# A change to a kernel

A Trainium2 kernel in Tile for eight cores. Each change is traced through the code before it is run; then its result is given, and at the end why.

## The inputs

From the reference program:

~~~python
kernel_name = 'mk_cond_seq_d2_seqx_r8_b1f871'
~~~

The reference program's inputs, by name, type and shape, before any split over the cores:

~~~text
x: bfloat16 [2, 512, 128]
cond_1024: bfloat16 [2, 128]
L0_cond_norm1_w: bfloat16 [128]
L0_cond_film1_w: bfloat16 [128, 256]
L0_cond_film1_b: bfloat16 [256]
L0_cond_q_w: bfloat16 [128, 128]
L0_cond_q_b: bfloat16 [128]
L0_cond_k_w: bfloat16 [128, 128]
L0_cond_k_b: bfloat16 [128]
L0_cond_v_w: bfloat16 [128, 128]
L0_cond_v_b: bfloat16 [128]
L0_cond_proj_w: bfloat16 [128, 128]
L0_cond_proj_b: bfloat16 [128]
L0_cond_norm2_w: bfloat16 [128]
L0_cond_film2_w: bfloat16 [128, 256]
L0_cond_film2_b: bfloat16 [256]
L0_cond_mlp_w1: bfloat16 [128, 512]
L0_cond_mlp_b1: bfloat16 [512]
L0_cond_mlp_w2: bfloat16 [512, 128]
L0_cond_mlp_b2: bfloat16 [128]
L1_cond_W_ada: bfloat16 [128, 128]
L1_cond_b_ada: bfloat16 [128]
L1_cond_ln1_g: bfloat16 [128]
L1_cond_ln1_b: bfloat16 [128]
L1_cond_Wqkv: bfloat16 [3072, 128]
L1_cond_qn_g: bfloat16 [64]
L1_cond_qn_b: bfloat16 [64]
L1_cond_kn_g: bfloat16 [64]
L1_cond_kn_b: bfloat16 [64]
L1_cond_Wout: bfloat16 [128, 1024]
L1_cond_mlp_g: bfloat16 [128]
L1_cond_mlp_b: bfloat16 [128]
L1_cond_Wgate: bfloat16 [8, 128]
L1_cond_fc1s: bfloat16 [8, 512, 128]
L1_cond_b1s: bfloat16 [8, 512]
L1_cond_fc2s: bfloat16 [8, 128, 512]
L1_cond_b2s: bfloat16 [8, 128]
~~~

## The kernel

This version passes the check below.

~~~python
import contextlib
from concourse import mybir
import concourse.bass as bass
from concourse.masks import make_identity
F32 = mybir.dt.float32
F16 = mybir.dt.float16
BF = mybir.dt.bfloat16
AF = mybir.ActivationFunctionType
ALU = mybir.AluOpType
AX = mybir.AxisListType
ENG = mybir.EngineType
GROUPS = [list(range(8))]
NLE = "natural_log_exp_and_others"
SAFE = 72.0
def input_shard_spec():
    return {
        "x": ("core_a", None, None),
        "cond_1024": ("core_a", None),
        "L1_cond_Wout": (None, ("core_b", "hbm")),
        "L1_cond_fc1s": (("core_a", "core_b", "hbm"), None, None),
        "L1_cond_fc2s": (("core_a", "core_b", "hbm"), None, None),
    }
def all_gather(tc, every, mine):
    with tc.collective(replica_groups=GROUPS, shared_outs=[every[:]], sems=1) as cc:
        (recv,) = cc.sems
        inc = cc.remote_dma_broadcast_einops(every[:], mine[:], remote_sem=recv, repeat="R p f -> S p R f")
        cc.wait_inc(recv, inc, acquire=[every[:]])
def all_to_all(tc, got, give):
    with tc.collective(replica_groups=GROUPS, shared_outs=[got[:]], sems=1) as cc:
        (recv,) = cc.sems
        inc = cc.remote_dma_broadcast_einops(got[:], give[:], remote_sem=recv, rearrange="R P S F -> S P R F")
        cc.wait_inc(recv, inc, acquire=[got[:]])
def kernel(tc, ins, outs):
    with tc.manual_schedule(engines={ENG.Activation, ENG.PE, ENG.DVE}):
        body(tc, ins, outs)
def body(tc, ins, outs):
    nc = tc.nc
    out = outs[0]
    I0 = lambda n: ins["L0_cond_" + n]
    I1 = lambda n: ins["L1_cond_" + n]
    V, S, T, G, SP = nc.vector, nc.scalar, nc.tensor, nc.gpsimd, nc.sync
    r1 = lambda ap, n=1: ap.rearrange("(a d) -> a d", a=n)
    with contextlib.ExitStack() as stack:
        sb = stack.enter_context(tc.sbuf_pool(name="sb", bufs=1))
        pw = stack.enter_context(tc.psum_pool(name="pw", bufs=1))
        def tl(shape, dt, name):
            return sb.tile(shape, dt, name=name)
        def scratch(shape, dt=F32):
            return pw.tile(list(shape), dt, name="w", tag="w", bufs=1)
        S.preload_act_table_set(NLE)
        wz = tl([128, 512], BF, "wz")
        V.memset(wz[:], 0.0)
        def warm(n, cols=512, alloc=scratch):
            w = alloc([128, 512])
            for _ in range(n):
                T.matmul(w[:, 0:cols], lhsT=wz[:, 0:128], rhs=wz[:, 0:cols], start=True, stop=True)
        ld = lambda o, i: SP.dma_start(out=o, in_=i)
        lg = lambda o, i: G.dma_start(out=o, in_=i)
        xall = tl([128, 4, 128], BF, "xall")
        vA = tl([4, 128], BF, "vA")
        vB0 = tl([2, 128], BF, "vB0")
        vB = tl([7, 128], BF, "vB")
        vC = tl([8, 128], BF, "vC")
        f1w = tl([128, 256], BF, "f1w")
        f2w = tl([128, 256], BF, "f2w")
        qkvw = tl([128, 3, 128], BF, "qkvw")
        projw = tl([128, 128], BF, "projw")
        projb = tl([1, 128], BF, "projb")
        w1b = tl([128, 512], BF, "w1b")
        w2b = tl([128, 4, 128], BF, "w2b")
        mlpb2 = tl([1, 128], BF, "mlpb2")
        fc1 = tl([128, 4, 128], BF, "fc1")
        fc2 = tl([128, 512], BF, "fc2")
        wq3 = tl([128, 3, 2, 128], BF, "wq3")
        wout = tl([128, 2, 128], BF, "wout")
        wada = tl([128, 128], BF, "wada")
        wgate = tl([8, 128], BF, "wgate")
        b1t = tl([128, 8, 128], BF, "b1t")
        b1r = tl([128, 128], BF, "b1r")
        b2row = tl([128, 1024], BF, "b2row")
        idf = tl([128, 128], F32, "idf")
        make_identity(nc, idf[:])
        ld(xall[:], ins["x"][0].rearrange("(p b) d -> p b d", b=4))
        lg(vA[3:4, :], ins["cond_1024"][:, :])
        ld(f1w[:], I0("film1_w")[:, :])
        ld(vA[0:1, :], r1(I0("norm1_w")))
        ld(vA[1:3, :], r1(I0("film1_b"), 2))
        ld(qkvw[:, 0, :], I0("q_w")[:, :])
        ld(qkvw[:, 1, :], I0("k_w")[:, :])
        lg(vB0[0:1, :], r1(I0("q_b")))
        lg(vB0[1:2, :], r1(I0("v_b")))
        ld(qkvw[:, 2, :], I0("v_w")[:, :])
        ld(projw[:], I0("proj_w")[:, :])
        lg(projb[:], r1(I0("proj_b")))
        ld(fc1[:], I1("fc1s")[0].rearrange("(c p) d -> p c d", p=128))
        ld(fc2[:], I1("fc2s")[0])
        ld(f2w[:], I0("film2_w")[:, :])
        ld(w1b[:], I0("mlp_w1")[:, :])
        lg(vB[0:1, :], r1(I0("norm2_w")))
        lg(vB[1:3, :], r1(I0("film2_b"), 2))
        lg(vB[3:7, :], r1(I0("mlp_b1"), 4))
        ld(w2b[:], I0("mlp_w2").rearrange("(c p) d -> p c d", p=128))
        lg(mlpb2[:], r1(I0("mlp_b2")))
        pid = SP.partition_id()
        grp = SP.snap(pid % 4)
        pv = V.partition_id()
        vgrp = V.snap(pv % 4)
        vb4 = nc.s_assert_within(V.snap((pv >> 2) * 4), 0, 4)
        pp = T.partition_id()
        pb4 = nc.s_assert_within(T.snap((pp >> 2) * 4), 0, 4)
        for c in range(3):
            ld(
                wq3[:, c, :, :],
                I1("Wqkv")[bass.ds(grp * 256 + c * 1024, 256), :].rearrange("(j p) d -> p j d", p=128),
            )
        lg(vC[0:1, :], r1(I1("b_ada")))
        lg(vC[1:2, :], r1(I1("ln1_g")))
        lg(vC[2:3, :], r1(I1("ln1_b")))
        ld(wout[:], I1("Wout")[:, :].rearrange("d (j p) -> d j p", j=2))
        ld(wada[:], I1("W_ada")[:, :])
        ld(wgate[:], I1("Wgate")[:, :])
        for i, n in enumerate(["qn_g", "qn_b", "kn_g"]):
            (lg if i == 0 else ld)(
                vC[3 + i : 4 + i, :].rearrange("a (r d) -> a r d", r=2),
                r1(I1(n)).unsqueeze(1).broadcast_to([1, 2, 64]),
            )
        ld(vC[6:7, :], r1(I1("mlp_g")))
        ld(vC[7:8, :], r1(I1("mlp_b")))
        G.memset(b1t[:], 0.0)
        G.memset(b2row[:], 0.0)
        ld(b1t[0:4], I1("b1s").rearrange("e (c p) -> c e p", c=4))
        for o, e in ((32, 3), (64, 6)):
            ld(b1r[o : o + 4, :], I1("b1s")[e].rearrange("(c p) -> c p", c=4))
        ld(b2row[0:1, :], I1("b2s").rearrange("(a e) d -> a (e d)", a=1))
        eps6 = tl([128, 1], F32, "eps6")
        V.memset(eps6[:], 1e-6)
        eps5 = tl([128, 1], F32, "eps5")
        V.memset(eps5[:], 1e-5)
        onesr = tl([1, 128], BF, "onesr")
        V.memset(onesr[:], 1.0)
        onesc = tl([128, 1], BF, "onesc")
        V.memset(onesc[:], 1.0)
        blk2 = tl([128, 2], F16, "blk2")
        V.memset(blk2[:], 0.0)
        V.memset(blk2[0:64, 0:1], 1.0)
        V.memset(blk2[64:128, 1:2], 1.0)
        idb = tl([128, 128], BF, "idb")
        V.tensor_copy(idb[:], idf[:])
        idh = tl([128, 128], F16, "idh")
        ind4 = tl([128, 4, 128], BF, "ind4")
        vp = tl([128, 4, 4, 64], F16, "vp")
        give = tl([128, 8, 136], F16, "give")
        row0 = tl([128, 128], BF, "row0")
        G.memset(row0[:], 0.0)
        G.memset(row0[0:1, :], 1.0)
        onesq = tl([128, 128], BF, "onesq")
        G.memset(onesq[:], 1.0)
        onesc2 = tl([128, 1], BF, "onesc2")
        G.memset(onesc2[:], 0.5)
        G.tensor_copy(idh[:], idf[:])
        G.memset(ind4[:], 0.0)
        for o in (0, 32, 64):
            G.tensor_copy(ind4[o : o + 4], idb[o : o + 4, o : o + 4].unsqueeze(2).broadcast_to([4, 4, 128]))
        def rsqrt(dst, src, scale, eps):
            S.activation(dst, src, AF.Ln, scale=scale, bias=eps[0 : dst.shape[0], :])
            S.activation(dst, dst, AF.Exp, scale=-0.5)
        x1 = tl([128, 128], F32, "x1")
        mine = tl([128, 128], F16, "mine")
        every = tl([128, 8, 128], F16, "every")
        eT = tl([128, 1024], BF, "eT")
        eW = tl([128, 8, 1024], BF, "eW")
        wqk = tl([128, 4, 128], F16, "wqk")
        wvh = tl([128, 2, 128], F16, "wvh")
        qg = tl([128, 2], F32, "qg")
        waT = tl([128, 136], F32, "waT")
        x1T = tl([128, 128], F32, "x1T")
        with tc.psum_pool(name="ps0", bufs=1) as ps0:
            def pt(shape=(128, 512), dt=F32):
                return ps0.tile(list(shape), dt, name="p", tag="p", bufs=7)
            warm(3)
            ss = tl([128, 5], F32, "ss")
            rs = tl([128, 5], F32, "rs")
            sqj = tl([128, 5, 128], F32, "sqj")
            xo = xall[:, bass.ds(vgrp, 1), :].rearrange("p a d -> p (a d)")
            V.scalar_tensor_tensor(sqj[:, 4, :], xo, 1.0, xo, op0=ALU.mult, op1=ALU.mult, accum_out=ss[:, 4:5])
            rsqrt(rs[:, 4:5], ss[:, 4:5], 1.0 / 128, eps6)
            xT = tl([128, 4, 128], F32, "xT")
            xtp = pt([128, 4, 128], BF)
            for b in range(4):
                T.transpose(xtp[:, b, :], xall[:, b, :], idb[:])
            for b in range(4):
                if b < 2:
                    S.activation(sqj[:, b, :], xall[:, b, :], AF.Square, accum_out=ss[:, b : b + 1])
                else:
                    V.scalar_tensor_tensor(
                        sqj[:, b, :], xall[:, b, :], 1.0, xall[:, b, :], op0=ALU.mult, op1=ALU.mult,
                        accum_out=ss[:, b : b + 1],
                    )
            rsqrt(rs[:, 0:4], ss[:, 0:4], 1.0 / 128, eps6)
            xn0 = tl([128, 128], F32, "xn0")
            V.tensor_scalar(xn0[:], xo, rs[:, 4:5], None, op0=ALU.mult)
            V.tensor_copy(xT[:], xtp[:])
            def columns(rows, n, name):
                p = pt([128, 16], BF)
                T.transpose(p[:, 0:n], rows[:], idb[0:n, 0:n])
                c = tl([128, n], F32, name)
                V.tensor_copy(c[:], p[:, 0:n])
                return c, p
            AB = tl([128, 4], F32, "AB")
            def film(j, w, nw, fb):
                fps = pt([128, 2])
                T.matmul(fps[:, 0:1], lhsT=w[:, 0:128], rhs=condb[:], start=True, stop=True)
                T.matmul(fps[:, 1:2], lhsT=w[:, 128:256], rhs=condb[:], start=True, stop=True)
                V.tensor_tensor(AB[:, 2 * j : 2 * j + 2], fps[:], fb, op=ALU.add)
                V.tensor_scalar(
                    AB[:, 2 * j : 2 * j + 1], AB[:, 2 * j : 2 * j + 1], 1.0, nw, op0=ALU.add, op1=ALU.mult
                )
            warm(4, 256)
            pA = pt([128, 16], BF)
            T.transpose(pA[:, 0:4], vA[:], idb[0:4, 0:4])
            condb = tl([128, 1], BF, "condb")
            V.tensor_copy(condb[:], pA[:, 3:4])
            cA = tl([128, 4], F32, "cA")
            V.tensor_copy(cA[:], pA[:, 0:4])
            hop = pt([128, 128])
            T.transpose(hop[:], xn0[:], idf[:])
            wps = pt([128, 2, 128], BF)
            for i in range(2):
                T.transpose(wps[:, i, :], qkvw[:, i, :], idb[:])
            wT = tl([128, 2, 128], BF, "wT")
            V.tensor_copy(wT[:], wps[:])
            pB0 = pt([128, 16], BF)
            T.transpose(pB0[:, 0:2], vB0[:], idb[0:2, 0:2])
            vcb = tl([128, 2], BF, "vcb")
            V.tensor_copy(vcb[:], pB0[:, 0:2])
            film(0, f1w, cA[:, 0:1], cA[:, 1:3])
            hTo = tl([128, 128], F32, "hTo")
            V.tensor_scalar(hTo[:], hop[:], AB[:, 0:1], AB[:, 1:2], op0=ALU.mult, op1=ALU.add)
            gps = pt([128, 128])
            T.matmul(gps[:], lhsT=wT[:, 0, :], rhs=wT[:, 1, :], start=True, stop=True)
            Gw = tl([128, 128], F32, "Gw")
            S.copy(Gw[:], gps[:])
            rrp = pt([128, 4, 128])
            for b in range(4):
                T.transpose(rrp[:, b, :], rs[:, b : b + 1].broadcast_to([128, 128]), idf[:])
            rrow = tl([128, 512], F32, "rrow")
            S.copy(rrow[:], rrp[:].rearrange("p a d -> p (a d)"))
            bqp = pt([128, 1])
            T.matmul(bqp[:], lhsT=wT[:, 1, :], rhs=vcb[:, 0:1], start=True, stop=True)
            warm(1, 256)
            qps = pt([128, 128])
            T.matmul(qps[:], lhsT=Gw[:], rhs=hTo[:], start=True, stop=True)
            bq = tl([128, 1], F32, "bq")
            V.tensor_copy(bq[:], bqp[:])
            qT = tl([128, 128], F32, "qT")
            V.tensor_scalar(qT[:], qps[:], bq[:], AB[:, 0:1], op0=ALU.add, op1=ALU.mult)
            wps2 = pt([128, 128], BF)
            T.transpose(wps2[:], qkvw[:, 2, :], idb[:])
            wvT = tl([128, 128], BF, "wvT")
            V.tensor_copy(wvT[:], wps2[:])
            warm(1, 256)
            sps = pt([128, 512])
            T.matmul(sps[:], lhsT=qT[:], rhs=xT[:].rearrange("p a d -> p (a d)"), start=True, stop=True)
            mps0 = pt([128, 128])
            T.matmul(mps0[:], lhsT=wvT[:], rhs=projw[:], start=True, stop=True)
            AM = tl([128, 2, 128], F32, "AM")
            S.activation(AM[:, 0, :], mps0[:], AF.Copy, scale=AB[:, 0:1])
            S.copy(AM[:, 1, :], mps0[:])
            sc0 = 128.0 ** -0.5
            ssb = tl([128, 512], F32, "ssb")
            mx = tl([128, 1], F32, "mx")
            V.tensor_tensor_reduce(
                out=ssb[:], in0=sps[:], in1=rrow[:], op0=ALU.mult, op1=ALU.max, scale=1.0, scalar=-3.0e38,
                accum_out=mx[:],
            )
            V.tensor_scalar(mx[:], mx[:], -sc0, None, op0=ALU.mult)
            cB, _ = columns(vB, 7, "cB")
            film(1, f2w, cB[:, 0:1], cB[:, 1:3])
            vbb = tl([128, 128], BF, "vbb")
            V.tensor_copy(vbb[:], vcb[:, 1:2].broadcast_to([128, 128]))
            Bb = tl([128, 128], F32, "Bb")
            V.tensor_copy(Bb[:], AB[:, 1:2].broadcast_to([128, 128]))
            eps_ = []
            def ept(half):
                ep = pt([128, 4, 128], BF)
                for c in range(4):
                    src = fc1[:, c, :] if half == 0 else fc2[:, c * 128 : (c + 1) * 128]
                    T.transpose(ep[:, c, :], src, idb[:])
                eps_.append(ep)
            ept(0)
            ept(1)
            up0 = pt([128, 4, 128])
            for b in range(4):
                T.matmul(up0[:, b, :], lhsT=xT[:, b, :], rhs=AM[:, 0, :], start=True, stop=True)
            p0 = tl([128, 4, 128], F32, "p0")
            den0 = tl([128, 1], F32, "den0")
            S.activation(p0[:].rearrange("p a d -> p (a d)"), ssb[:], AF.Exp, scale=sc0, bias=mx[:], accum_out=den0[:])
            w1f = tl([128, 512], F32, "w1f")
            G.tensor_copy(w1f[:], w1b[:])
            w2f = tl([128, 4, 128], F32, "w2f")
            G.tensor_copy(w2f[:], w2b[:])
            V.tensor_copy(eT[:, 0:512], eps_[0][:].rearrange("p a d -> p (a d)"))
            U = tl([128, 4, 128], F32, "U")
            S.copy(U[:].rearrange("p a d -> p (a d)"), up0[:].rearrange("p a d -> p (a d)"))
            pps = [pt([128, 2, 128]), pt([128, 2, 128])]
            pT = tl([128, 4, 128], F32, "pT")
            for b in range(4):
                T.transpose(pps[b % 2][:, b // 2, :], p0[:, b, :], idf[:])
            for b in range(4):
                if b % 2 == 0:
                    V.tensor_scalar(pT[:, b, :], pps[0][:, b // 2, :], rs[:, b : b + 1], None, op0=ALU.mult)
                else:
                    S.activation(pT[:, b, :], pps[1][:, b // 2, :], AF.Copy, scale=rs[:, b : b + 1])
            V.tensor_copy(eT[:, 512:1024], eps_[1][:].rearrange("p a d -> p (a d)"))
            all_gather(tc, eW, eT)
            rd0 = tl([128, 1], F32, "rd0")
            V.reciprocal(rd0[:], den0[:])
            sil = tl([128, 1], F32, "sil")
            S.activation(sil[:], cA[:, 3:4], AF.Exp, scale=-1.0)
            cps = pt([128, 128])
            T.matmul(cps[:], lhsT=vbb[:], rhs=projw[:], start=True, stop=False)
            T.matmul(cps[:], lhsT=onesr[:], rhs=projb[:], start=False, stop=False)
            T.matmul(cps[:], lhsT=Bb[:], rhs=AM[:, 1, :], start=False, stop=True)
            xc = tl([128, 128], F32, "xc")
            V.tensor_tensor(xc[:], xo, cps[:], op=ALU.add)
            ops = pt([128, 128])
            for b in range(4):
                T.matmul(ops[:], lhsT=pT[:, b, :], rhs=U[:, b, :], start=(b == 0), stop=(b == 3))
            x1a = tl([128, 128], F32, "x1a")
            V.scalar_tensor_tensor(x1a[:], ops[:], rd0[:], xc[:], op0=ALU.mult, op1=ALU.add)
            ss2 = tl([128, 1], F32, "ss2")
            V.scalar_tensor_tensor(sqj[:, 0, :], x1a[:], 1.0, x1a[:], op0=ALU.mult, op1=ALU.mult, accum_out=ss2[:])
            wqp = pt([128, 4, 128], BF)
            for c in range(2):
                for j in range(2):
                    T.transpose(wqp[:, 2 * c + j, :], wq3[:, c, j, :], idb[:])
            wqf = tl([128, 8, 64], F32, "wqf")
            V.tensor_copy(wqf[:], wqp[:].rearrange("p a (h d) -> p (a h) d", d=64))
            rsqrt(ss2[:], ss2[:], 1.0 / 128, eps6)
            S.preload_act_table(AF.Gelu)
            wvp = pt([128, 2, 128], BF)
            for j in range(2):
                T.transpose(wvp[:, j, :], wq3[:, 2, j, :], idb[:])
            S.copy(wvh[:], wvp[:])
            xn2 = tl([128, 128], F32, "xn2")
            V.tensor_scalar(xn2[:], x1a[:], ss2[:], None, op0=ALU.mult)
            warm(1, 256)
            misc = pt([128, 544], BF)
            T.transpose(misc[:, 0:128], wada[:], idb[:])
            T.transpose(misc[:, 128:136], wgate[:], idb[0:8, 0:8])
            for j in range(2):
                T.transpose(misc[:, 256 + 128 * j : 384 + 128 * j], wout[:, j, :], idb[:])
            xp = pt([128, 128])
            T.matmul(xp[:], lhsT=idf[:], rhs=x1a[:], start=True, stop=False)
            T.matmul(xp[:], lhsT=onesr[:], rhs=mlpb2[:], start=False, stop=False)
            warm(2, 256)
            h2p = pt([128, 128])
            T.transpose(h2p[:], xn2[:], idf[:])
            h2T = tl([128, 128], F32, "h2T")
            V.tensor_scalar(h2T[:], h2p[:], AB[:, 2:3], AB[:, 3:4], op0=ALU.mult, op1=ALU.add)
            V.tensor_scalar(sil[:], sil[:], 1.0, None, op0=ALU.add)
            V.reciprocal(sil[:], sil[:])
            V.tensor_tensor(sil[:], sil[:], cA[:, 3:4], op=ALU.mult)
            V.tensor_copy(waT[:], misc[:, 0:136])
            woT = tl([128, 2, 136], F16, "woT")
            V.tensor_copy(woT[:, :, 0:128], misc[:, 256:512].rearrange("p (j d) -> p j d", j=2))
            wgb = tl([128, 8], BF, "wgb")
            V.tensor_copy(wgb[:], misc[:, 128:136])
            wsum = tl([128, 8], F32, "wsum")
            V.reduce_sum(wsum[:], wqf[:], axis=AX.X)
            V.tensor_scalar(wsum[:], wsum[:], 1.0 / 64, None, op0=ALU.mult)
            warm(3, 256)
            uT = tl([128, 4, 128], F32, "uT")
            upA = []
            for c in range(4):
                upA.append(pt([128, 128]))
                T.matmul(upA[c][:], lhsT=w1f[:, c * 128 : (c + 1) * 128], rhs=h2T[:], start=True, stop=True)
            for c in range(4):
                S.activation(uT[:, c, :], upA[c][:], AF.Gelu, bias=cB[:, 3 + c : 4 + c])
            S.preload_act_table_set(NLE)
            for c in range(4):
                T.matmul(xp[:], lhsT=uT[:, c, :], rhs=w2f[:, c, :], start=False, stop=(c == 3))
            shp = pt([128, 24])
            T.matmul(shp[:, 0:1], lhsT=waT[:, 0:128], rhs=sil[:], start=True, stop=True)
            for j in range(2):
                T.matmul(shp[:, 8 + 8 * j : 16 + 8 * j], lhsT=wout[:, j, :], rhs=wgb[:], start=True, stop=True)
            st1 = tl([128, 6], F32, "st1")
            mv1 = tl([128, 2], F32, "mv1")
            V.bn_stats(st1[:], xp[:])
            V.bn_aggr(mv1[:], st1[:])
            cCp = pt([128, 8], BF)
            T.transpose(cCp[:], vC[:], idb[0:8, 0:8])
            cC = tl([128, 8], F32, "cC")
            V.tensor_copy(cC[:], cCp[:])
            rsqrt(mv1[:, 1:2], mv1[:, 1:2], 1.0, eps5)
            def layer_norm(xn, x, nm):
                st = tl([128, 6], F32, "st" + nm)
                mv = tl([128, 2], F32, "mv" + nm)
                V.bn_stats(st[:], x)
                V.bn_aggr(mv[:], st[:])
                rsqrt(mv[:, 1:2], mv[:, 1:2], 1.0, eps5)
                V.tensor_scalar(xn[:], x, mv[:, 0:1], mv[:, 1:2], op0=ALU.subtract, op1=ALU.mult)
            lnb = tl([128, 1], F32, "lnb")
            V.scalar_tensor_tensor(lnb[:], shp[:, 0:1], cC[:, 0:1], cC[:, 2:3], op0=ALU.add, op1=ALU.add)
            xn3 = tl([128, 128], F32, "xn3")
            V.tensor_scalar(xn3[:], xp[:], mv1[:, 0:1], mv1[:, 1:2], op0=ALU.subtract, op1=ALU.mult)
            warm(44, 64)
            h3p = pt([128, 128])
            T.transpose(h3p[:], xn3[:], idf[:])
            warm(6, 256)
            V.tensor_scalar(mine[:], h3p[:], cC[:, 1:2], lnb[:], op0=ALU.mult, op1=ALU.add)
            V.tensor_copy(x1[:], xp[:])
            all_gather(tc, every, mine)
            G.memset(give[:], 0.0)
            V.tensor_copy(woT[:, :, 128:136], shp[:, 8:24].rearrange("p (j d) -> p j d", j=2))
            V.tensor_tensor(
                wqk[:].rearrange("p a (h d) -> p (a h) d", d=64),
                wqf[:],
                wsum[:].unsqueeze(2).broadcast_to([128, 8, 64]),
                op=ALU.subtract,
            )
            x1p = pt([128, 128])
            T.transpose(x1p[:], x1[:], idf[:])
            V.tensor_copy(x1T[:], x1p[:])
            V.tensor_scalar(qg[:], cC[:, 3:5], cC[:, 5:6], 0.125, op0=ALU.mult, op1=ALU.mult)
            warm(28, 64)
        qn = tl([128, 2, 512], F16, "qn")
        kn = tl([128, 2, 512], F16, "kn")
        ps1 = stack.enter_context(tc.psum_pool(name="ps1", bufs=1))
        inner = contextlib.ExitStack()
        psq = inner.enter_context(tc.psum_pool(name="psq", bufs=1))
        if True:
            def two():
                return psS.tile([128, 2, 512], F32, name="s", tag="s", bufs=2)
            def one(shape, dt=F32):
                return ps1.tile(list(shape), dt, name="a", tag="a", bufs=3)
            hBf = every[:, bass.ds(pb4, 4), :]
            vw = scratch([128, 64])
            var = vw[:, 0:32].rearrange("p (j i b o) -> p j i b o", j=2, i=2, b=4)
            rv = tl([128, 2, 2, 4, 2], F16, "rv")
            rl = tl([128, 2, 2, 4, 2], F32, "rl")
            qks, sqs = [], []
            for j in range(2):
                qk = [one([128, 512]) if j else psq.tile([128, 512], F32, name=f"qk{i}", tag=f"qk{i}", bufs=1) for i in range(2)]
                for i in range(2):
                    T.matmul(qk[i][:], lhsT=wqk[:, 2 * i + j, :], rhs=hBf, start=True, stop=True)
                qks.append(qk)
                sqs.append(tl([128, 2, 512], F16, f"sq{j}"))
            raw = tl([128, 2, 2, 512], F16, "raw")
            q2 = tl([128, 2, 512], BF, "q2")
            okf = tl([128, 1], F32, "okf")
            okb = tl([128, 1], BF, "okb")
            oki = tl([1, 1], mybir.dt.int32, "oki")
            def variance(j, i):
                for b in range(4):
                    T.matmul(
                        var[:, j, i, b, :], lhsT=sqs[j][:, i, b * 128 : (b + 1) * 128], rhs=blk2[:],
                        start=True, stop=True,
                    )
            def rsq(c):
                S.activation(rl[c], var[c], AF.Ln, scale=1.0 / 64, bias=eps5[:])
                S.activation(rv[c], rl[c], AF.Exp, scale=-0.5)
            bcs = {}
            def spread(j, i):
                if j == 0:
                    bcs[j, i] = one([128, 4, 128], F16)[:]
                elif i == 0:
                    both = one([128, 2, 4, 128], F16)
                    bcs[1, 0], bcs[1, 1] = both[:, 0], both[:, 1]
                for b in range(4):
                    for o in range(2):
                        T.transpose(
                            bcs[j, i][64 * o : 64 * o + 64, b, :],
                            rv[:, j, i, b, o : o + 1].broadcast_to([128, 64]),
                            idh[:],
                        )
            def apply_q(j):
                r = bcs[j, 0].rearrange("p b n -> p (b n)")
                V.scalar_tensor_tensor(qn[:, j, :], raw[:, j, 0, :], qg[:, 0:1], r, op0=ALU.mult, op1=ALU.mult)
            def bias_q(j):
                V.tensor_scalar(qn[:, j, :], qn[:, j, :], qg[:, 1:2], None, op0=ALU.add)
            def apply_k(j, c):
                r = bcs[j, 1].rearrange("p b n -> p (b n)")
                V.tensor_tensor(kn[:, j, c], raw[:, j, 1, c], r[:, c], op=ALU.mult)
            pes = {}
            sps_ = {}
            def smm(j, b, n=0):
                sp_ = two()
                if n:
                    warm(n, 256, lambda s: sp_[:, 1, :])
                for o in range(2):
                    T.matmul(
                        sp_[:, o, :],
                        lhsT=kn[64 * o : 64 * o + 64, j, b * 128 : (b + 1) * 128],
                        rhs=qn[64 * o : 64 * o + 64, j, :],
                        start=True,
                        stop=True,
                    )
                sps_[j, b] = sp_
            def sexp(j, b, split=False):
                pe = sb.tile([128, 2, 512], BF, name="pe", tag="pe", bufs=8)
                if split:
                    for h in H:
                        S.activation(pe[:, :, h], sps_[j, b][:, :, h], AF.Exp)
                else:
                    S.activation(pe[:], sps_[j, b][:], AF.Exp)
                pes[j, b] = pe
            def scores(j, b):
                smm(j, b)
                sexp(j, b)
            def vproj(b, cp, alloc=None):
                hb = every[:, bass.ds(pb4 + b, 1), :].rearrange("p a d -> p (a d)")
                vpp = (alloc or one)([128, 256])
                T.matmul(vpp[:], lhsT=hb, rhs=wvh[:].rearrange("p j d -> p (j d)"), start=True, stop=True)
                cp(vp[:, b, :, :].rearrange("p h d -> p (h d)"), vpp[:])
            accs = {}
            oT = [tl([128, 512], F16, f"oT{j}") for j in range(2)]
            rd = [tl([128, 512], F32, f"rd{j}") for j in range(2)]
            H = [slice(0, 256), slice(256, 512)]
            def values(j, b, halves=(0, 1)):
                for hf in halves:
                    for o in range(2):
                        T.matmul(
                            accs[j, hf][64 * o : 64 * o + 64, 0, :],
                            lhsT=vp[:, b, 2 * j + o, :],
                            rhs=pes[j, b][:, o, H[hf]],
                            start=(b == 0), stop=False,
                        )
            def dens(j, p, halves=(0, 1), last=False):
                for hf in halves:
                    for o in range(2):
                        T.matmul(
                            accs[j, hf][64 * o : 64 * o + 64, 1, :], lhsT=onesq[:, 0:64], rhs=p[:, o, H[hf]],
                            start=False, stop=last,
                        )
            pairs = {}
            def pair(j, a, eng):
                p = tl([128, 2, 512], BF, f"pr{j}{a}")
                eng.tensor_tensor(p[:], pes[j, a][:], pes[j, a + 1][:], op=ALU.add)
                pairs[j, a] = p
            def norm(j, hf, act=False):
                a = accs[j, hf]
                if act:
                    S.activation(rd[j][:, H[hf]], rd[j][:, H[hf]], AF.Exp, scale=-1.0)
                else:
                    V.reciprocal(rd[j][:, H[hf]], a[:, 1, :])
                V.tensor_tensor(oT[j][:, H[hf]], a[:, 0, :], rd[j][:, H[hf]], op=ALU.mult)
            def log(j, hf):
                S.activation(rd[j][:, H[hf]], accs[j, hf][:, 1, :], AF.Ln)
            def project(pr, j, hf):
                for k in range(2):
                    c = 128 * (2 * hf + k)
                    T.matmul(
                        pr[hf][:, k, :], lhsT=oT[j][:, c : c + 128], rhs=woT[:, j, :],
                        start=(j == 0 and k == 0), stop=(j == 1 and k == 1),
                    )
            def psv(shape):
                return psq.tile(list(shape), F32, name="v0")
            def spare(shape):
                return psq.tile(list(shape), F32, name="qk1", tag="qk1", bufs=1)
            LO, HI, ALL = slice(0, 128), slice(128, 512), slice(0, 512)
            J0Q, J0K, J1 = (slice(None), 0, 0), (slice(None), 0, 1), (slice(None), 1)
            S.activation(sqs[0][:, 0, :], qks[0][0][:], AF.Square)
            V.tensor_copy(raw[:, 0, 1, :], qks[0][1][:])
            V.tensor_tensor(sqs[0][:, 1, :], raw[:, 0, 1, :], raw[:, 0, 1, :], op=ALU.mult)
            V.tensor_copy(raw[:, 0, 0, :], qks[0][0][:])
            variance(0, 0)
            S.copy(raw[:, 1, 0, :], qks[1][0][:])
            rsq(J0Q)
            vproj(0, S.copy, psv)
            warm(2, 256, spare)
            variance(0, 1)
            spread(0, 0)
            rsq(J0K)
            warm(2, 256, spare)
            S.copy(raw[:, 1, 1, :], qks[1][1][:])
            spread(0, 1)
            apply_q(0)
            apply_k(0, LO)
            bias_q(0)
            vproj(1, S.copy)
            warm(2, 256, spare)
            inner.close()
            psS = inner.enter_context(tc.psum_pool(name="psS", bufs=1))
            smm(0, 0)
            sexp(0, 0)
            apply_k(0, HI)
            for i in range(2):
                V.tensor_tensor(sqs[1][:, i, :], raw[:, 1, i, :], raw[:, 1, i, :], op=ALU.mult)
            smm(0, 1)
            vproj(2, V.tensor_copy)
            for i in range(2):
                variance(1, i)
            rsq(J1)
            vproj(3, V.tensor_copy)
            sexp(0, 1)
            smm(0, 2)
            spread(1, 0)
            spread(1, 1)
            sexp(0, 2)
            G.tensor_tensor(q2[:, 0, :], qn[:, 0, :], qn[:, 0, :], op=ALU.mult)
            apply_q(1)
            bias_q(1)
            apply_k(1, LO)
            V.tensor_tensor(q2[:, 1, :], qn[:, 1, :], qn[:, 1, :], op=ALU.mult)
            apply_k(1, HI)
            smm(0, 3)
            sexp(0, 3)
            for hf in range(2):
                accs[0, hf] = one([128, 2, 256])
            accs[1, 0] = one([128, 2, 256])
            values(0, 0)
            values(0, 1)
            smm(1, 0)
            sexp(1, 0)
            pair(0, 0, V)
            for j in range(2):
                for b in range(4):
                    T.matmul(
                        vw[:, 32 + 8 * j + 2 * b : 34 + 8 * j + 2 * b], lhsT=q2[:, j, b * 128 : (b + 1) * 128],
                        rhs=blk2[:], start=True, stop=True,
                    )
            V.reduce_max(okf[:], vw[:, 32:48], axis=AX.X)
            V.tensor_scalar(okb[:], okf[:], SAFE * SAFE / 64.0, None, op0=ALU.is_le)
            pair(0, 2, V)
            values(0, 2)
            smm(1, 1)
            sexp(1, 1)
            T.matmul(vw[0:1, 48:49], lhsT=okb[:], rhs=onesc[:], start=True, stop=True)
            V.tensor_copy(oki[:], vw[0:1, 48:49])
            values(0, 3)
            smm(1, 2)
            sexp(1, 2)
            dens(0, pairs[0, 0])
            dens(0, pairs[0, 2], last=True)
            smm(1, 3)
            sexp(1, 3, True)
            pair(1, 0, V)
            accs[1, 1] = scratch([128, 2, 256])
            for b in range(3):
                values(1, b)
            safe = nc.values_load(oki[:], engines=[ENG.PE, ENG.Activation, ENG.DVE], min_val=0, max_val=128)
            norm(0, 0)
            dens(1, pairs[1, 0])
            dens(1, pes[1, 2])
            for hf in range(2):
                values(1, 3, (hf,))
                dens(1, pes[1, 3], (hf,), True)
            log(0, 1)
            norm(0, 1, True)
            log(1, 0)
            log(1, 1)
            pr = [one([128, 2, 136]), one([128, 2, 136])]
            for hf in range(2):
                project(pr, 0, hf)
            warm(8, 128, lambda s: two()[:, 0, :])
            norm(1, 0, True)
            project(pr, 1, 0)
            norm(1, 1, True)
            warm(6, 128, one)
            project(pr, 1, 1)
            warm(3, 256, one)
            for hf in range(2):
                V.tensor_copy(give[:, bass.ds(vb4 + 2 * hf, 2), :], pr[hf][:])
            inner.close()
        with tc.If(safe != 128):
            for h in range(4):
                j, o = h // 2, h % 2
                for nb in range(4):
                    xs = one([128, 512], F32)
                    T.matmul(
                        xs[:], lhsT=qn[64 * o : 64 * o + 64, j, nb * 128 : (nb + 1) * 128],
                        rhs=kn[64 * o : 64 * o + 64, j, :], start=True, stop=True,
                    )
                    xm = sb.tile([128, 1], F32, name="xm", tag="xm", bufs=2)
                    V.reduce_max(xm[:], xs[:], axis=AX.X, negate=True)
                    xe = sb.tile([128, 4, 128], BF, name="xe", tag="xe", bufs=2)
                    xr = sb.tile([128, 1], F32, name="xr", tag="xr", bufs=2)
                    S.activation(xe[:].rearrange("p b m -> p (b m)"), xs[:], AF.Exp, bias=xm[:], accum_out=xr[:])
                    V.reciprocal(xr[:], xr[:])
                    V.tensor_scalar(xe[:], xe[:], xr[:], None, op0=ALU.mult)
                    xt = one([128, 4, 128], BF)
                    for b in range(4):
                        T.transpose(xt[:, b, :], xe[:, b, :], idb[:])
                    xp_ = sb.tile([128, 4, 128], BF, name="xp_", tag="xp_", bufs=2)
                    V.tensor_copy(xp_[:], xt[:])
                    xo_ = one([128, 128], F32)
                    for b in range(4):
                        T.matmul(
                            xo_[64 * o : 64 * o + 64, :], lhsT=vp[:, b, h, :], rhs=xp_[:, b, :],
                            start=(b == 0), stop=(b == 3),
                        )
                    V.tensor_copy(oT[j][64 * o : 64 * o + 64, nb * 128 : (nb + 1) * 128], xo_[64 * o : 64 * o + 64, :])
            px = [one([128, 2, 136]), one([128, 2, 136])]
            for hf in range(2):
                for j in range(2):
                    project(px, j, hf)
                for c in (0, 4):
                    V.tensor_copy(give[:, c + 2 * hf : c + 2 * hf + 2, :], px[hf][:])
        got = tl([128, 8, 136], F16, "got")
        all_to_all(tc, got, give)
        if True:
            ps2 = stack.enter_context(tc.psum_pool(name="ps2", bufs=1))
            tkp = one([128, 128])
            grow = [one([128, 4, 128]), one([128, 4, 128])]
            lp = scratch([128, 8])
            yp = [ps2.tile([128, 4, 128], F32, name=f"yp{k}") for k in range(2)]
            for k in range(2):
                T.matmul(
                    yp[k][:].rearrange("p a d -> p (a d)"),
                    lhsT=row0[:],
                    rhs=b2row[:, 512 * k : 512 * k + 512],
                    start=True,
                    stop=False,
                )
            fps = {}
            def fill(e):
                if e in (2, 3, 6, 7):
                    fps[e] = one([128, 4, 128])
                else:
                    fps[e] = ps2.tile([128, 4, 128], F32, name="f", tag="f", bufs=2)
                o = {2: 0, 3: 32, 6: 64}.get(e)
                w, i = (b1t[:, e, :], ind4[:]) if o is None else ((b1r[:] if o else b1t[:, 2, :])[o : o + 4], ind4[o : o + 4])
                T.matmul(
                    fps[e][:].rearrange("p a d -> p (a d)"), lhsT=w, rhs=i.rearrange("p a d -> p (a d)"),
                    start=True, stop=False,
                )
            T.matmul(tkp[:], lhsT=x1T[:], rhs=idf[:], start=True, stop=False)
            T.matmul(lp[:], lhsT=x1T[:], rhs=waT[:, 128:136], start=True, stop=False)
            for r in range(8):
                T.matmul(lp[:], lhsT=idh[:], rhs=got[:, r, 128:136], start=False, stop=(r == 7))
            for r in range(8):
                T.matmul(tkp[:], lhsT=idh[:], rhs=got[:, r, 0:128], start=False, stop=(r == 7))
            fill(0)
            fill(1)
            warm(3, 256, lambda s: grow[1][:].rearrange("p a d -> p (a d)"))
            st2 = tl([128, 6], F32, "st2")
            mv2 = tl([128, 2], F32, "mv2")
            lm = tl([128, 1], F32, "lm")
            V.reduce_max(lm[:], lp[:], axis=AX.X, negate=True)
            ge = tl([128, 8], F32, "ge")
            gs = tl([128, 1], F32, "gs")
            S.activation(ge[:], lp[:], AF.Exp, bias=lm[:], accum_out=gs[:])
            V.bn_stats(st2[:], tkp[:])
            gate = tl([128, 8], F32, "gate")
            V.reciprocal(gs[:], gs[:])
            V.tensor_scalar(gate[:], ge[:], gs[:], None, op0=ALU.mult)
            V.bn_aggr(mv2[:], st2[:])
            gall = tl([128, 8, 8], F32, "gall")
            all_gather(tc, gall, gate)
            rsqrt(mv2[:, 1:2], mv2[:, 1:2], 1.0, eps5)
            S.preload_act_table(AF.Gelu_apprx_tanh)
            tok = tl([128, 128], F32, "tok")
            V.tensor_copy(tok[:], tkp[:])
            xn4 = tl([128, 128], F32, "xn4")
            V.tensor_scalar(xn4[:], tkp[:], mv2[:, 0:1], mv2[:, 1:2], op0=ALU.subtract, op1=ALU.mult)
            gT = tl([128, 128], BF, "gT")
            gp = scratch([128, 128])
            def rows(es):
                for e in es:
                    T.transpose(grow[e // 4][:, e % 4, :], gate[:, e : e + 1].broadcast_to([128, 128]), idf[:])
            rows(range(4))
            T.transpose(gp[:], xn4[:], idf[:])
            gsb = tl([128, 8, 128], F32, "gsb")
            V.tensor_copy(gsb[:, 0, :], grow[0][:, 0, :])
            V.tensor_scalar(gT[:], gp[:], cC[:, 6:7], cC[:, 7:8], op0=ALU.mult, op1=ALU.add)
            rows(range(4, 8))
            S.copy(gsb[:, 1:4, :], grow[0][:, 1:4, :])
            S.copy(gsb[:, 4:8, :], grow[1][:])
            cms = [tl([128, 8, 128], BF, f"cm{e}") for e in range(8)]
            on_act = lambda e, r: (r == 6 and e >= 4) or (r == 5 and e == 7)
            on_pool = lambda e, r: r == 7 or (r == 6 and e < 4)
            def compare(e, a=0, n=6):
                V.tensor_tensor(
                    cms[e][:, a:n, :], gsb[:, e, :].unsqueeze(1).broadcast_to([128, n - a, 128]),
                    gall[:, a:n, e : e + 1].broadcast_to([128, n - a, 128]), op=ALU.is_lt,
                )
            for e in range(6):
                compare(e)
            for e in range(8):
                G.tensor_scalar(cms[e][:, 7, :], gsb[:, e, :], gall[:, 7, e : e + 1], None, op0=ALU.is_lt)
                if on_pool(e, 6):
                    G.tensor_scalar(cms[e][:, 6, :], gsb[:, e, :], gall[:, 6, e : e + 1], None, op0=ALU.is_lt)
            hds = {}
            def up(e):
                fp = fps[e]
                for c in range(4):
                    T.matmul(fp[:, c, :], lhsT=eW[:, e, c * 128 : (c + 1) * 128], rhs=gT[:], start=False, stop=(c == 3))
                hd = sb.tile([128, 4, 128], BF, name="hd", tag="hd", bufs=8)
                S.activation(hd[:], fp[:], AF.Gelu_apprx_tanh)
                hds[e] = hd
            def down(e):
                for c in range(4):
                    T.matmul(
                        yp[e // 4][:, e % 4, :], lhsT=hds[e][:, c, :], rhs=eW[:, e, 512 + c * 128 : 512 + (c + 1) * 128],
                        start=False, stop=(c == 3 and e % 4 == 3),
                    )
            cnt = scratch([128, 8])
            cnts = {e: cnt for e in (0, 1, 2, 3, 7)}
            def sign(e):
                for r in range(8):
                    if e < 8 and on_act(e, r):
                        S.activation(cms[e][:, r, :], gsb[:, e, :], AF.Sign, scale=-1.0, bias=gall[:, r, e : e + 1])
            def count(e):
                cnt = cnts[e]
                for r in (7, 6, 5, 0, 1, 2, 3, 4):
                    half = on_act(e, r)
                    T.matmul(
                        cnt[:, e : e + 1], lhsT=cms[e][:, r, :], rhs=(onesc2 if half else onesc)[:],
                        start=(e in (0, 4, 6, 7) and r == 7), stop=(e in (3, 5, 6, 7) and r == 4),
                    )
                    if half:
                        T.matmul(cnt[:, e : e + 1], lhsT=onesq[:], rhs=onesc2[:], start=False, stop=False)
            wm = tl([128, 8], F32, "wm")
            z = tl([128, 7, 128], BF, "z")
            def weigh(a, b):
                V.scalar_tensor_tensor(wm[:, a:b], cnts[a][:, a:b], 127.75, gate[:, a:b], op0=ALU.is_lt, op1=ALU.mult)
            def scaled(es):
                for e in es:
                    S.activation(z[:, e, :], yp[e // 4][:, e % 4, :], AF.Copy, scale=wm[:, e : e + 1])
            def merge(es):
                for e in es:
                    T.matmul(fo[:], lhsT=idb[:], rhs=z[:, e, :], start=(e == 0), stop=(e == 5))
            up(0)
            up(1)
            for e in (2, 3, 6):
                fill(e)
            up(2)
            up(3)
            fill(4)
            up(4)
            sign(4)
            fill(5)
            up(5)
            down(0)
            sign(5)
            fill(7)
            up(6)
            down(1)
            fo = one([128, 128])
            sign(6)
            count(0)
            down(2)
            up(7)
            down(3)
            count(1)
            count(2)
            down(4)
            sign(7)
            count(3)
            down(5)
            down(6)
            compare(6, 0, 3)
            weigh(0, 4)
            compare(6, 3, 6)
            cnts[4] = cnts[5] = ps2.tile([128, 8], F32, name="f", tag="f", bufs=2)
            cnts[6] = ps2.tile([128, 8], F32, name="f", tag="f", bufs=2)
            count(4)
            count(5)
            down(7)
            compare(7, 0, 2)
            weigh(4, 6)
            scaled(range(6))
            count(6)
            merge((0, 1))
            compare(7, 2, 5)
            weigh(6, 7)
            t1 = tl([128, 128], F32, "t1")
            V.scalar_tensor_tensor(t1[:], yp[1][:, 2, :], wm[:, 6:7], tok[:], op0=ALU.mult, op1=ALU.add)
            merge((2, 3))
            merge((4, 5))
            count(7)
            V.tensor_tensor(t1[:], t1[:], fo[:], op=ALU.add)
            weigh(7, 8)
            fin = tl([128, 128], BF, "fin")
            V.scalar_tensor_tensor(fin[:], yp[1][:, 3, :], wm[:, 7:8], t1[:], op0=ALU.mult, op1=ALU.add)
            fall = tl([128, 8, 128], BF, "fall")
            all_gather(tc, fall, fin)
            SP.dma_start(
                out=out.rearrange("a (p b) d -> p a b d", b=4), in_=fall[:].rearrange("p (a b) d -> p a b d", a=2)
            )
~~~

## The check

Each version is built for the chip and then run in the instruction-level simulator with its race detector on. The run must end, and the outputs must be finite and agree with the reference within bounds. A version can fail by a data race, a semaphore race, a deadlock, NaN or inf, wrong values, a read of memory that it has not written, or a refusal by the build. The simulator fills memory that was never written with NaN and refuses most reads of bytes that still belong to an earlier tile. Tile gives a tile its slot at its first write; tiles of one tag take their slots in the order in which the code first writes them, while other ready work may be reordered; a deadlock over slots is found when the kernel is built. The race detector takes semaphore waits and drains, with what follows from them, as order. Queue order serves between TensorE's matmuls and transposes, except in the row-tile case below; on another engine it does not order a compute instruction's write after an earlier compute instruction's read, whatever the distance. It also counts as data races, when nothing orders them, two engines on one PSUM bank and 32-partition quadrant, reads included; two matmuls from different row tiles of one tiling mode into one bank and quadrant; and two Pool instructions in which different Q7 cores both read or both write the same 16 partitions, the cores being counted from each operand's start partition. A wait on an engine's compute instruction covers its earlier compute instructions. Most reads of SBUF or PSUM bytes last written under another tensor's name are refused, padding included.

## Change 1, to the kernel above

~~~diff
--- before.py
+++ after.py
@@ -744,14 +744,14 @@
             V.bn_stats(st2[:], tkp[:])
             gate = tl([128, 8], F32, "gate")
             V.reciprocal(gs[:], gs[:])
+            V.bn_aggr(mv2[:], st2[:])
             V.tensor_scalar(gate[:], ge[:], gs[:], None, op0=ALU.mult)
-            V.bn_aggr(mv2[:], st2[:])
+            tok = tl([128, 128], F32, "tok")
+            V.tensor_copy(tok[:], tkp[:])
             gall = tl([128, 8, 8], F32, "gall")
             all_gather(tc, gall, gate)
             rsqrt(mv2[:, 1:2], mv2[:, 1:2], 1.0, eps5)
             S.preload_act_table(AF.Gelu_apprx_tanh)
-            tok = tl([128, 128], F32, "tok")
-            V.tensor_copy(tok[:], tkp[:])
             xn4 = tl([128, 128], F32, "xn4")
             V.tensor_scalar(xn4[:], tkp[:], mv2[:, 0:1], mv2[:, 1:2], op0=ALU.subtract, op1=ALU.mult)
             gT = tl([128, 128], BF, "gT")
@@ -766,10 +766,9 @@
             V.tensor_scalar(gT[:], gp[:], cC[:, 6:7], cC[:, 7:8], op0=ALU.mult, op1=ALU.add)
             rows(range(4, 8))
             S.copy(gsb[:, 1:4, :], grow[0][:, 1:4, :])
-            S.copy(gsb[:, 4:8, :], grow[1][:])
             cms = [tl([128, 8, 128], BF, f"cm{e}") for e in range(8)]
-            on_act = lambda e, r: (r == 6 and e >= 4) or (r == 5 and e == 7)
-            on_pool = lambda e, r: r == 7 or (r == 6 and e < 4)
+            on_act = lambda e, r: (r == 6 and e >= 5) or (r == 5 and e == 7)
+            on_pool = lambda e, r: r == 7 or (r == 6 and e < 5)
             def compare(e, a=0, n=6):
                 V.tensor_tensor(
                     cms[e][:, a:n, :], gsb[:, e, :].unsqueeze(1).broadcast_to([128, n - a, 128]),
@@ -823,6 +822,7 @@
                     T.matmul(fo[:], lhsT=idb[:], rhs=z[:, e, :], start=(e == 0), stop=(e == 5))
             up(0)
             up(1)
+            S.copy(gsb[:, 4:8, :], grow[1][:])
             for e in (2, 3, 6):
                 fill(e)
             up(2)
~~~

### Trace

1. The diff, hunk by hunk.
 - Hunk 1: `V.bn_aggr(mv2...)` moves ahead of the `gate` multiply; `tok` and its copy from `tkp` move ahead of `all_gather(tc, gall, gate)`. Buffers: `mv2`, `st2`, `gate`, `tok`, PSUM `tkp` (tag "a").
 - Hunk 2: `S.copy(gsb[:, 4:8, :], grow[1][:])` leaves its place after `rows(range(4, 8))`; `on_act` for r=6 becomes e>=5, `on_pool` for r=6 becomes e<5.
 - Hunk 3: the same copy reappears after `up(1)`, before `for e in (2, 3, 6): fill(e)`.

2. Hunk 1 on DVE. Order becomes reduce_max, bn_stats, reciprocal, bn_aggr, gate, tok copy, gather. `bn_aggr` reads `st2`, written by `V.bn_stats` earlier. `gate` reads `ge` and `gs`; both are still written before. `tok` is first read in `V.scalar_tensor_tensor(t1[:], yp[1][:, 2, :], ..., tok[:])`, far later. `rsqrt(mv2[:, 1:2])` still follows `bn_aggr`. Tile derives the semaphores from accesses. Nothing is left open there.

3. Does the tok copy meet another engine on the bank of `tkp`? The last TensorE write is the r=7 matmul with stop=True, and the copy depends on it. `lp` sits in pool `pw`, another bank, so ScalarE reading `lp` does not collide.

4. Tag "a", bufs=3, first-write order in the tail: `tkp`, `grow[0]`, `grow[1]`. The yp matmuls are in ps2. `tkp` is written first by `T.matmul(tkp[:]...start=True)`. `grow[1]` is first written by the `warm(3, ...)` lambda, before `grow[0]`, written in `rows(range(4))`. So the slots fill in order tkp, grow[1], grow[0].
 Next "a" tiles: `fill(2)`, `fill(3)`, `fill(6)`, then `fill(7)`, then `fo`. fill(2) needs one of the three released. Releases: `tkp` after xn4 (DVE), `grow[0]` after `S.copy(gsb[:, 1:4])`, `grow[1]` after the moved copy.

5. Question: does the moved copy, now behind `up(0)` and `up(1)` on ScalarE, form a slot cycle? The manual schedule covers Activation, PE and DVE, so their program order is kept. ScalarE: gsb 1:4 copy, GELU 0, GELU 1, gsb 4:8 copy, then GELU 2. PE: rows(4..7), up(0), up(1), fill(2), fill(3), fill(6), up(2). GELU 0 and 1 need fps[0], fps[1] from tag "f", filled earlier, plus `eW` and `gT`. fill(6), at the latest, waits for the moved copy, which waits for GELU 1, which waits for up(1) on PE, earlier than fill(6). The copy precedes fill(2) in code, so all accessors of `grow[1]` are recorded before the slot is asked for. No cycle on PE or ACT.

6. DVE in that chain. `compare(e)` for e in 0..5 reads `gsb[:, e, :]`; e=4 and 5 need the moved copy. In program order, though, those compares are traced before the moved copy: `for e in range(6): compare(e)` stands above `up(0)`. The first writer of `gsb[:, 4:8, :]` was the removed line, ahead of `cms`. Now the only writes traced before the compares are `V.tensor_copy(gsb[:, 0, :]...)` and `S.copy(gsb[:, 1:4, :]...)`.

7. Consequence: `compare(4)` reads `gsb[:, 4, :]` with no earlier write. Dependencies follow tracing order by access history, so the read takes no RAW edge on the later copy; rather the copy gets a WAR edge on the read. The same holds for `G.tensor_scalar(cms[e][:, 7, :], gsb[:, e, :], ...)` for e=4..7 and, with the new split, for `cms[4][:, 6, :]`. Could another line supply those bytes? `gsb` is a bufs=1 tile of its own name in `sb`, written by nothing else. So its blocks 4 to 7 hold no data under that name and the simulator's fill is NaN.

8. Does the WAR edge turn it into a deadlock instead? The compares wait only for `gall` and cms slots, and Pool likewise; neither waits on the copy. up(0) and up(1) do not wait on the compares. So the run proceeds and reads unwritten `gsb`.

9. The e=4 split, for completeness. `sign(4)` now issues nothing, Pool writes `cms[4][:, 6, :]`, and `count(4)` takes rhs `onesc` with no extra half row: 6 DVE, 2 Pool, 0 ACT = 8 rows. For e=5, Pool 7, ACT 6, DVE 0..5. For e=6 ACT 6 likewise; e=7 ACT 5 and 6, with DVE 0..4 through `compare(7, 0, 2)` and `(7, 2, 5)`. Coverage is complete.

10. Ranking. The unwritten read in `compare(4)` is certain on every schedule. Comparisons on NaN would give 0 or wrong counts, but the refused read comes first. Forecast: a read of memory never written, first at `compare(4)` on DVE or at Pool's e=4 comparison.

Verdict before the run: it reads memory that it has not written, or goes out of bounds (chance of passing: 3 in 100).

### Result

The version read memory that it had not written, or went out of bounds.

~~~text
concourse.bass_interp.WorkerFailure: Worker process crashed during simulation: 1 (exit code 1), 2 (exit code 1), 3 (exit code 1), 4 (exit code 1), 5 (exit code 1), 6 (exit code 1), 7 (exit code 1), 8 (exit code 1)
Worker 1 raised RuntimeError: Attempt to read data for sbuf tensor gsb_1332 (id: 199) accessed memory that's uninitialized
(The other workers' errors are in this exception's `raised`, and on stderr.)
~~~

## Trying a fix

Steps 6 and 7 found this fault. Worker 1's "sbuf tensor gsb_1332 (id: 199)" is `gsb`, whose blocks 4 to 7 the DVE and Pool comparisons read before the moved copy. Moving both comparison loops behind it supplies the order and keeps the copy after `up(1)`.

~~~diff
--- before.py
+++ after.py
@@ -775,10 +775,4 @@
                     gall[:, a:n, e : e + 1].broadcast_to([128, n - a, 128]), op=ALU.is_lt,
                 )
-            for e in range(6):
-                compare(e)
-            for e in range(8):
-                G.tensor_scalar(cms[e][:, 7, :], gsb[:, e, :], gall[:, 7, e : e + 1], None, op0=ALU.is_lt)
-                if on_pool(e, 6):
-                    G.tensor_scalar(cms[e][:, 6, :], gsb[:, e, :], gall[:, 6, e : e + 1], None, op0=ALU.is_lt)
             hds = {}
             def up(e):
@@ -824,4 +818,10 @@
             up(1)
             S.copy(gsb[:, 4:8, :], grow[1][:])
+            for e in range(6):
+                compare(e)
+            for e in range(8):
+                G.tensor_scalar(cms[e][:, 7, :], gsb[:, e, :], gall[:, 7, e : e + 1], None, op0=ALU.is_lt)
+                if on_pool(e, 6):
+                    G.tensor_scalar(cms[e][:, 6, :], gsb[:, e, :], gall[:, 6, e : e + 1], None, op0=ALU.is_lt)
             for e in (2, 3, 6):
                 fill(e)
~~~

Every comparison that reads blocks 4 to 7 of `gsb` now follows their write and waits for it. DVE keeps its own order. The new wait leads to the ACT copy, GELU 1, `up(1)` and `gT`, all ahead of the comparisons, so no cycle forms. `count` and `sign` still come later, and each count keeps its eight terms. The remaining risk is a slot or race fault that the crash hid, which looks small. Chance of passing: 92 in 100.

The patched version passed the check.

The run confirms that the read of unwritten bytes is gone and that no race, slot cycle or wrong value shows; the patched version was not run on a chip. The patch cures the fault and keeps all three hunks, though none was tested alone. On DVE, `compare(4)` and `compare(5)`, and on Pool the comparisons for e=4 to 7, now wait for a copy that stands behind GELU 1; that place comes from the change, not from the patch.

## Why change 1 failed

Tile draws a read's dependency from accesses already traced, so a read traced ahead of the only write of its bytes gets no wait on it; the write waits for the read instead. Before the change the copy stood above `cms`, ahead of both loops.

A chip would be harmed too (not run): the counts for experts 4, 5, 6 and 7 would rest on stale SBUF bytes. This is inferred from the code order.

The trace in hindsight. The forecast was right, and steps 6 and 7 decided it. Two sentences of the trace are false, though the forecast does not rest on them. Step 4 opens with the first-write order `tkp`, `grow[0]`, `grow[1]`, which its own next lines correct: `warm(3, ...)` stands before `rows(range(4))`. Step 8 says that the compares wait only for `gall` and cms slots, while those for e=0 to 3 also depend on the writes of `gsb` blocks 0 to 3; that neither they nor Pool wait on the moved copy stands. Recounted: step 9 gives e=4 six DVE rows, two Pool rows and no ACT row, and e=7 five DVE, one Pool and two ACT, eight each. The failing run reached execution, so the build found no slot cycle, as steps 5 and 8 held. Which reader came first stays open. The new e=4 split is also in the patched version, which passed.

To carry over. When a copy that fills part of a tile is moved later in a Tile kernel, list every read of those slices between the old and new place, loops on other engines included; a read traced before its only write gets no wait on it.
